# A change to a kernel

A Trainium2 kernel in raw Bass. Each change is traced through the code before it is run; then its result is given, and at the end why.

## The inputs

From the reference program:

~~~python
kernel_name = 'mk_xattn_ffn_d1_seqx_r8_1b0d84'
~~~

The reference program's inputs, by name, type and shape:

~~~text
x: float32 [64, 64, 256]
ctx_2048: float32 [64, 64, 256]
mask_BxSx4224_bf0: bool [64, 64, 528]
L0_xattn_wq: float32 [256, 256]
L0_xattn_wk: float32 [256, 256]
L0_xattn_wv: float32 [256, 256]
L0_xattn_wo: float32 [256, 256]
L0_ffn_router_weight: float32 [32, 256]
L0_ffn_w_gate: float32 [32, 256, 96]
L0_ffn_w_up: float32 [32, 256, 96]
L0_ffn_w_down: float32 [32, 96, 256]
L0_ffn_sw_gate: float32 [256, 512]
L0_ffn_sw_up: float32 [256, 512]
L0_ffn_sw_down: float32 [512, 256]
L0_ffn_sgate_w: float32 [256, 1]
~~~

## The kernel

This version passes the check below. Parts that the changes do not touch are left out, as marked.

~~~python
from contextlib import ExitStack
import numpy as np
import concourse.bass as bass
from concourse import mybir
ALU = mybir.AluOpType
ACT = mybir.ActivationFunctionType
AXIS = mybir.AxisListType
F32 = mybir.dt.float32
F32R = mybir.dt.float32r
BF16 = mybir.dt.bfloat16
F16 = mybir.dt.float16
I32 = mybir.dt.int32
U32 = mybir.dt.uint32
P = 128
D = 256
DC = D // P
SEQ = 64
EXPERTS = 32
TOP = 4
F = 96
FS = 512
QUARTER = 32
EPS = 1e-5
SCALE = 1.0 / 16.0
ROW = D + 2 * TOP
RING = 6
STAGED = 12
BLOCK_SCATTERS = 2 * TOP
def build_xattn_moe(nc, x, ctx, ctx_t, wq_t, wk_t, wv_t, wo_t, router_t, w_gate_up, w_down,
                    sw_gate_up, sw_down, sent, returned, out):
    tokens = x.shape[0]
    tiles = tokens // P
    blocks = tiles // 2
    slot_tiles = (tokens * TOP + QUARTER * EXPERTS) // P
    whole_tiles = (tokens * TOP - (P - QUARTER) * EXPERTS) // P
    mixed_tiles = slot_tiles - whole_tiles
    columns = whole_tiles + 4 * mixed_tiles
    pairs = slot_tiles // 2
    groups = tokens // 512
    GT = 4
    FB = FS // P
    EARLY = 3
    SENT_A_STEP = 6
    FIRST_SENT = 7
    HEADS = 4
    DOWNS = 4
    YR = 4
    FIRST_MIXED = 3
    LEAD = 2 * FIRST_MIXED
    assert blocks >= STAGED and pairs % 4 == 0 and tokens * TOP == tiles * P * TOP
    assert whole_tiles == LEAD + 3 * mixed_tiles + 2 and EARLY * 512 >= 4 * 2 * DC * F
    x_v = x.rearrange("(t p) d -> p t d", p=P)
    ctx_v = ctx.rearrange("(q k) d -> k q d", k=SEQ)
    ctx_t_v = ctx_t.rearrange("(c p) t -> p c t", p=P)
    out_v = out.rearrange("(t p) d -> p t d", p=P)
    sent_head = sent[0:EXPERTS * tokens].rearrange("(e r) w -> r e w", r=tokens)[0:P]
    returned_v = returned[P * slot_tiles:P * slot_tiles + tokens * TOP].rearrange("(t p k) d -> p t k d", p=P, k=TOP)
    with ExitStack() as stack:
        def sb(name, shape, dt=F32):
            return stack.enter_context(nc.sbuf_tensor(name, shape, dt))
        def sem(name):
            return stack.enter_context(nc.semaphore(name))
        def under(*parts):
            with ExitStack() as passing:
                return [passing.enter_context(nc.sbuf_tensor(name, [P, words], dt))
                        for name, words, dt in parts]
        def by_chunk(which, n=0):
            return which[:, n * DC * D:(n + 1) * DC * D].rearrange("p (c e) -> p c e", c=DC)
        def by_tile(which, n=0):
            return which[:, n * 2 * D:(n + 1) * 2 * D].rearrange("p (j d) -> p j d", j=2)
# ... lines 71 to 77 left out
        ident_r = sb("ident_r", [P, P], F32R)
# ... lines 79 to 114 left out
            arena2[0:EXPERTS, 1024 + columns * n:1024 + columns * n + columns] for n in range(8))
        tile_named = arena2[:, 1024:1024 + columns]
        row_of = arena2[:, 1024 + columns:1024 + 2 * columns].bitcast(I32)
        expert_of = arena2[:, 1024 + 2 * columns:1024 + 3 * columns].bitcast(I32)
        tile_row = arena[F:P, 0:columns].bitcast(I32)
        tile_expert = arena[F:P, columns:2 * columns].bitcast(I32)
        loaded_all, = under(("loaded", STAGED * 2 * ROW, F32R))
        rows = sb("rows", [P, STAGED, 2, ROW])
        staged_r = loaded_all[:, :].rearrange("p (u s w) -> p u s w", u=STAGED, s=2)
        loaded = staged_r[:, 0:RING, :, :]
        no_row = rows[:, STAGED - 1, 0, :]
        stats = sb("stats", [P, 2, 6])
        moments = sb("moments", [P, 2, 2])
        rstd = sb("rstd", [P, 4])
        h_stats = sb("h_stats", [P, 2, 6])
        h_moments = sb("h_moments", [P, 2, 2])
        var_eps = sb("var_eps", [P, 4])
# ... lines 132 to 141 left out
        top_idx = [sb(f"top_idx{n}", [P, 2, 8], U32) for n in range(2)]
# ... lines 143 to 147 left out
        place_no = sb("place_no", [P, tiles, TOP])
        before = sb("before", [P, P], F16)
# ... lines 150 to 176 left out
        psum = [stack.enter_context(nc.psum_tensor(f"bank{i}", [P, 512], F32)) for i in range(8)]
        b_t, b_q, b_k, b_v, b_s, b_p, b_o, b_y = psum
# ... lines 179 to 183 left out
        ends_view = b_p[0:EXPERTS, 404:406]
        total_view = b_p[0:EXPERTS, 408:409]
        from_view, new_view = b_p[:, 0:columns], b_p[:, columns:2 * columns]
        gt_banks = (b_t, b_p)
        gu_views = [bank[:, 0:4 * F].rearrange("p (s f) -> p s f", s=2) for bank in (b_q, b_o)]
        down_banks = (b_k, b_y)
        gate_banks, up_banks, sum_banks = (b_q, b_s), (b_v, b_k), (b_y, b_o)
        drain_gates, drain_ups, drain_sums = (b_k, b_t), (b_v, b_s), (b_o, b_q)
        S = {n: sem(n) for n in (
            "consts", "dve_consts", "no_rows", "shared_w", "expert_w", "down_w",
            "x_stats", "x_moments", "x_var", "rstd_ready", "xn_ready", "xnt_psum", "xnt_ready", "xnt_lo_ready",
            "w_hi_ready", "w_lo_ready",
            "q_psum", "qt_ready", "k_psum", "kt_ready", "v_psum", "v_ready",
# ... lines 197 to 206 left out
            "sg_psum", "su_psum", "silu_ready", "shared_act", "shared_psum", "unit_psum", "shared_added",
            "pick_step", "first_gates", "out_done")}
        w_in = [sem(f"{w}_in") for w in ("wq", "wk", "wv", "wo", "router")]
        x_in = [sem(f"x_in{u}") for u in range(2)]
        ctx_in = [sem(f"ctx_in{u}") for u in range(2)]
        ctxt_in = [sem(f"ctxt_in{u}") for u in range(2)]
        rows_sent = [sem(f"rows_sent{u}") for u in range(STAGED)]
        tile_in = [sem(f"tile_in{u}") for u in range(RING)]
        down_sent = [sem(f"down_sent{u}") for u in range(DOWNS)]
        picked_in = [sem(f"picked_in{u}") for u in range(YR)]
        AMID, BEHIND = EARLY, EARLY + 1
        POOL_CONSTS = 17
        IDENT_MADE = 5
        WARMING = 24
        GATED = 2 * GT
        WARMING_ON = 3
        DVE_CONSTS = 2
        MARK = {"diffs": 1, "padded": 8, "from": 31, "gate_den": 35}
        def wait(eng, name, count):
            if count > 0:
                eng.wait_ge(S[name], count)
        def drained(n):
            return range(2 * (n - blocks), 2 * (n - blocks) + 2)
        def there(b):
            return 0 <= b < blocks
        def tile_of(t):
            return resid[:, t, :]
        def unit_after(pair):
            k = (pair - 4) // 5
            return k if (pair - 4) % 5 == 0 and 0 <= k < 2 * FB + GT else None
        def mixed(pair):
            return (pair - FIRST_MIXED) % 2 == 0 and 0 <= (pair - FIRST_MIXED) // 2 < mixed_tiles
        def mixed_until(pair):
            return min(max((pair - FIRST_MIXED) // 2 + 1, 0), mixed_tiles)
        def column_of(pair):
            return 2 * pair + 3 * mixed_until(pair - 1)
        def tile_loads(pair):
            return sum(5 if mixed(p) else 2 for p in range(pair % RING, pair + 1, RING))
        def quarter(q):
            return slice(QUARTER * q, QUARTER * q + QUARTER)
        def sums_until(g):
            return g - (1 if g > AMID else 0)
        TURNS = ((0, 1, 0, 3), (1, 1, 0, 3), (1, 1, 0, 2), (1, 1, 1, 0))
        assert len(TURNS) == groups - BEHIND and sum(map(sum, TURNS)) == tiles // 2
        def weighed_by(g, f):
            done = sum(map(sum, TURNS[:max(g - BEHIND, 0)]))
            return done + (sum(TURNS[g - BEHIND][:f + 1]) if g >= BEHIND else 0)
        block = stack.enter_context(nc.Block())
        @block.sync
        def _(sp):
            def load_x(b):
                u, n = b % 2, b // 2
                if n > 0:
                    sp.wait_ge(x_in[u], 16 * n)
                sp.dma_start(resid[:, 2 * b:2 * b + 2, :], x_v[:, 2 * b:2 * b + 2, :]) \
                    .then_inc(x_in[u], 16)
            def load_ctx_t(b):
                wait(sp, "scores_psum", b - 1)
                sp.dma_start(ctxt_sb[b % 2], ctx_t_v[:, :, 256 * b:256 * b + 256]) \
                    .then_inc(ctxt_in[b % 2], 16)
            def load_ctx(b):
                wait(sp, "o_psum", b - 1)
                sp.dma_start(values[b % 2][0:SEQ, :, :], ctx_v[:, 4 * b:4 * b + 4, :]).then_inc(ctx_in[b % 2], 16)
            def load_experts(n):
                e = EXPERTS // blocks
                sp.dma_start(w_gu[:, :, e * n:e * n + e, :], w_gate_up[:, :, e * n:e * n + e, :]) \
                    .then_inc(S["expert_w"], 16)
            load_x(0)
            for n in range(-2, blocks):
# ... lines 276 to 281 left out
                if 1 <= n <= HEADS:
                    if n == 1:
                        sp.wait_ge(S["consts"], POOL_CONSTS)
                    e = EXPERTS // HEADS
                    sp.dma_start(sent_head[:, e * n - e:e * n, :],
                                 no_row.unsqueeze(1).broadcast_to([P, e, ROW])).then_inc(S["no_rows"], 16)
                if n in (3, 4):
                    c = n - 3
                    sp.dma_start(ws_gu[:, c, :], sw_gate_up[:, c, :]).then_inc(S["shared_w"], 16)
                if n == 5:
                    sp.dma_start(ws_d[:, :, :], sw_down).then_inc(S["shared_w"], 16)
                if n > HEADS:
                    load_experts(n - HEADS - 1)
            for n in range(blocks - HEADS - 1, blocks):
                load_experts(n)
            sp.wait_ge(S["y_psum"], blocks)
            sp.dma_start(w_dn, w_down).then_inc(S["down_w"], 16)
            sp.wait_ge(S["tables_ready"], 5)
            for u in range(STAGED):
                sp.wait_ge(rows_sent[u], 16 * BLOCK_SCATTERS * len(range(u, blocks, STAGED)))
            for pair in range(pairs):
                u = pair % RING
                first, size = column_of(pair), QUARTER if mixed(pair) else P
                _, at = nc.values_load_multi_w_load_instructions(
                    tile_row[0:1, first:first + (5 if mixed(pair) else 2)], engines=[mybir.EngineType.SP],
                    min_val=0, max_val=EXPERTS * tokens - size,
                    skip_runtime_bounds_check_because="a tile's first row is a row of an expert's "
                                                      "region, at most its count less a tile on")
                wait(sp, "gt_psum", pair - RING + 1)
                wait(sp, "back_ready", (pair - RING) // 2 + 1)
                for q in range(P // size):
                    sp.dma_start(loaded[size * q:size * q + size, u, 0, :].bitcast(F32), sent[bass.ds(at[q], size), :]) \
                        .then_inc(tile_in[u], 16)
                sp.dma_start(loaded[:, u, 1, :].bitcast(F32), sent[bass.ds(at[P // size], P), :]).then_inc(tile_in[u], 16)
            sp.wait_ge(S["down_psum"], pairs)
            for u in range(DOWNS):
                sp.wait_ge(down_sent[u], 32 * (pairs // DOWNS))
            for i in range(tiles // 2):
                wait(sp, "pick_step", 2 * TOP * (i - YR + 1))
                sp.dma_start(picked[i % YR], returned_v[:, 2 * i:2 * i + 2, :, :]) \
                    .then_inc(picked_in[i % YR], 16)
            sp.wait_ge(S["pick_step"], TOP * tiles)
            for t in range(tiles - GT, tiles):
                sp.wait_ge(S["shared_added"], t + 1)
                sp.dma_start(out_v[:, t, :], tile_of(t)).then_inc(S["out_done"], 16)
            sp.wait_ge(S["out_done"], 16 * (groups - 1 + GT))
        @block.gpsimd
        def _(pool):
# ... lines 330 to 332 left out
            pool.memset(upto[:, :], 1.0).then_inc(c, 1)
            pool.memset(no_row, 0.0).then_inc(c, 1)
            pool.wait_ge(c, 4)
            pool.affine_select(out=ident[:, :], in_=ident[:, :], compare_op=ALU.not_equal, fill=1.0,
# ... lines 337 to 360 left out
            def inverse_roots(n):
                first, last = (0 if there(n + 2) else 2), (4 if there(n - 3) else 2)
                if first < last:
                    wait(pool, "x_var", min(n + 3, blocks))
                    wait(pool, "h_var_s", n - 2)
                    wait(pool, "xn_ready", min(n + 2, blocks))
                    wait(pool, "hn_ready", n - 3)
                    pool.tensor_tensor(rstd[:, first:last], var_eps[:, first:last], neg_half[:, first:last],
                                       ALU.pow).then_inc(S["rstd_ready"], 1)
                    roots_made[0] += 1
            sends = [(b, j, k) for b in range(blocks) for j in range(2) for k in range(TOP)]
            sent_now = [0]
            breaths = [0]
            def send():
                b, j, k = sends[sent_now[0]]
                sent_now[0] += 1
                u = b % STAGED
                if b == 0:
                    pool.wait_ge(S["no_rows"], 16 * HEADS)
                wait(pool, "numbered", b + 1)
                wait(pool, "named_ready", b + 1)
                wait(pool, "slot_ready", b + 1)
                pool.indirect_dma_start(
                    out=sent,
                    out_offset=bass.IndirectOffsetOnAxis(ap=slot[:, 2 * b + j, k:k + 1], axis=0),
                    in_=rows[:, u, j, :], in_offset=None).then_inc(rows_sent[u], 16)
            def breathe(times):
                for _ in range(times):
                    wait(pool, "breath", breaths[0] - len(pause) + 1)
                    pool.memset(pause[breaths[0] % len(pause)][:, :], 0.0).then_inc(S["breath"], 1)
                    breaths[0] += 1
            def may_send(n):
                return sent_now[0] < len(sends) and sends[sent_now[0]][0] <= n
            for n in range(-2, blocks + 5):
                if FIRST_SENT <= n < blocks:
                    wait(pool, "xnt_ready", n + 1)
                for _ in range(SENT_A_STEP if n < blocks else 2 * SENT_A_STEP):
                    if may_send(n - FIRST_SENT):
                        send()
                inverse_roots(n)
            while sent_now[0] < len(sends):
                send()
                breathe(3)
            for pair in range(pairs):
                u = pair % DOWNS
                wait(pool, "back_ready", pair // 2 + 1)
                wait(pool, "down_ready", pair + 1)
                for s in range(2):
                    t = 2 * pair + s
                    if s == 1:
                        wait(pool, "act_e_ready", min(pair + 6, pairs))
                    pool.indirect_dma_start(
                        out=returned,
                        out_offset=bass.IndirectOffsetOnAxis(ap=back[:, t:t + 1], axis=0),
                        in_=down_e[u][:, s, :], in_offset=None).then_inc(down_sent[u], 16)
        @block.scalar
        def _(act):
# ... lines 418 to 421 left out
            act.wait_ge(S["consts"], IDENT_MADE)
            act.copy(ident_r[:, :], ident[:, :]).then_inc(S["rounded"], 1)
            for place in (xn_r, o_sb_r):
                act.copy(place.rearrange("p j (c q) -> p (j c) q", c=DC),
                         ident[:, :].unsqueeze(1).broadcast_to([P, 2 * DC, P])).then_inc(S["rounded"], 1)
            act.copy(probs_r, ident[:, :].unsqueeze(1).broadcast_to([P, 2, P])).then_inc(S["rounded"], 1)
            def weight_hi(n):
                act.wait_ge(w_in[n], 16)
                act.copy(w_hi[n], w_att[n]).then_inc(S["w_hi_ready"], 1)
            def shared_silu(g, f):
                wait(act, "shared_psum", sums_until(g))
                wait(act, "sg_psum", FB * g + f + 1)
                act.activation(act_t[:, f, :], gate_banks[f % 2][:, :], ACT.Silu) \
                    .then_inc(S["silu_ready"], 1)
            def drain_silu(part):
                wait(act, "sg_psum", part + 1)
                act.activation(act_t[:, part % FB, :], drain_gates[part % 2][:, :], ACT.Silu) \
                    .then_inc(S["silu_ready"], 1)
            weight_hi(0)
            weight_hi(1)
            def number(b):
                wait(act, "hn_ready", b + 1)
                act.copy(rows[:, b % STAGED, :, D + TOP:ROW], place_no[:, 2 * b:2 * b + 2, :]) \
                    .then_inc(S["numbered"], 1)
            def name(b):
                wait(act, "top_idx_ready", b + 1)
                act.activation(rows[:, b % STAGED, :, D:D + TOP], top_idx[b % 2][:, :, 0:TOP].bitcast(I32),
                               ACT.Identity, bias=one[:, :]).then_inc(S["named_ready"], 1)
            for n in range(-1, blocks + 5):
                if there(n - 1):
                    b = n - 1
                    wait(act, "v_psum", b + 1)
                    for h in range(2):
# ... lines 455 to 457 left out
                if there(n - 5):
                    b = n - 5
                    wait(act, "logits_psum", b + 1)
                    wait(act, "pos_psum", b)
                    act.copy(logits[:, 2 * b:2 * b + 2, :], logit_view).then_inc(S["logits_ready"], 1)
                if there(n - 1):
                    b = n - 1
# ... lines 465 to 470 left out
                if there(n - 2):
                    wait(act, "o_psum", n - 1)
                    act.copy(o_sb.rearrange("p j d -> p (j d)"), b_o[:, :]).then_inc(S["o_ready"], 1)
                if there(n - 5):
                    number(n - 5)
# ... lines 476 to 480 left out
                if there(n):
                    wait(act, "k_psum", n + 1)
                    act.copy(kt.rearrange("p c t -> p (c t)"), b_k[:, :]).then_inc(S["kt_ready"], 1)
                if there(n - 1):
                    wait(act, "probst_psum", n)
# ... lines 486 to 500 left out
                if there(n - 2):
                    wait(act, "ot_psum", n - 1)
                    wait(act, "y_psum", n - 2)
                    act.copy(ot_hi.rearrange("p c t -> p (c t)"), b_q[:, :]).then_inc(S["ot_ready"], 1)
                if there(n + 1):
                    wait(act, "v_psum", n + 1)
                    wait(act, "xnt_psum", n + 2)
                    act.copy(xnt_hi.rearrange("p c t -> p (c t)"), b_t[:, :]).then_inc(S["xnt_ready"], 1)
                    if n == -1:
                        weight_hi(2)
# ... lines 511 to 518 left out
            def expert_gt(pair):
                wait(act, "gu_psum", pair - 1)
                wait(act, "gt_psum", pair + 1)
                act.copy(gt[pair % 2].rearrange("p s c q -> p (s c q)"), gt_banks[pair % 2][:, :]) \
                    .then_inc(S["gt_ready"], 1)
            def expert_silu(pair):
                wait(act, "act_et_psum", pair - 1)
                wait(act, "gu_psum", pair + 1)
                act.activation(act_e[pair % 2], gu_views[pair % 2][:, :, 0:F], ACT.Silu) \
                    .then_inc(S["gate_e_ready"], 1)
            copied_e = {}
            def experts_to_copy(pair):
                first = column_of(pair)
                more = 7 if mixed(pair + 2) else 0
                _, values = nc.values_load_multi_w_load_instructions(
                    tile_expert[0:1, first:first + 4 + more], engines=[mybir.EngineType.Activation],
                    min_val=0, max_val=EXPERTS - 1,
                    skip_runtime_bounds_check_because="a tile's first row over the rows of a region "
                                                      "is the number of an expert")
                copied_e[pair], copied_e[pair + 2] = values[0:4], values[7:11]
            def copy_gate_up(pair):
                if pair == FIRST_MIXED:
                    act.wait_ge(S["su_psum"], FB * EARLY)
                    act.wait_ge(S["expert_w"], 16 * blocks)
                wait(act, "gu_psum", pair - 1 if pair > FIRST_MIXED else 0)
                for q in range(4):
                    last = act.copy(gu_copy[:, q, :, :],
                                    w_gu[:, :, bass.ds(copied_e[pair][q], 1), :]
                                    .rearrange("p c e f -> p c (e f)"))
                last.then_inc(S["gu_copied"], 1)
            def copy_down(pair):
                if pair == FIRST_MIXED:
                    act.wait_ge(S["down_w"], 16)
                wait(act, "down_psum", pair - 1 if pair > FIRST_MIXED else 0)
                for q in (2, 3):
                    last = act.copy(dn_copy[:, q, :], w_dn[:, bass.ds(copied_e[pair][q], 1), :]
                                    .rearrange("f e d -> f (e d)"))
                last.then_inc(S["dn_copied_act"], 1)
# ... lines 557 to 573 left out
            def store(g):
                act.wait_ge(S["pick_step"], TOP * GT * (g + 1))
                act.wait_ge(S["shared_added"], GT * (g + 1))
                act.dma_start(out_v[:, GT * g:GT * (g + 1), :], resid[:, GT * g:GT * (g + 1), :]) \
                    .then_inc(S["out_done"], 16)
# ... lines 579 to 590 left out
        def _(pe):
            pe.wait_ge(S["consts"], IDENT_MADE)
            def warm(times):
                for n in range(times):
                    pe.transpose(b_y[:, P * (n % 4):P * (n % 4) + P], ident[:, :], ident[:, :])
# ... lines 596 to 598 left out
            def three_products(out_view, column, stationary, moving, late_sem=None, count=0):
                terms = [(0, 0), (0, 1), (1, 0)] if column else [(0, 0), (1, 0), (0, 1)]
                for n, (s_part, m_part) in enumerate(terms):
                    if n == 2 and late_sem is not None:
                        wait(pe, late_sem, count)
                    for c in range(DC):
                        last = pe.matmul(out_view, stationary(s_part, c), moving(m_part, c),
                                         start=(n == 0 and c == 0), stop=(n == 2 and c == DC - 1))
                return last
            def shared_products(g, f, bank, first_column, done):
                at = first_column + P * f
                for c in range(DC):
                    last = pe.matmul(bank[:, :], ws_gu[:, c, at:at + P],
                                     hnt[:, c, 512 * g:512 * g + 512],
                                     start=(c == 0), stop=(c == DC - 1))
                last.then_inc(S[done], 1)
            def shared_gate(g, f):
                wait(pe, "silu_ready", FB * g + f - 1)
                shared_products(g, f, gate_banks[f % 2], 0, "sg_psum")
            def shared_up(g, f):
                wait(pe, "shared_act", FB * g + f - 1)
                shared_products(g, f, up_banks[f % 2], FS, "su_psum")
            def shared_gate_up(g, f):
                shared_gate(g, f)
                shared_up(g, f)
            def last_down(g):
                wait(pe, "shared_added", GT * g)
                for f in range(FB):
                    wait(pe, "shared_act", FB * g + f + 1)
                    for t in range(GT):
                        last = pe.matmul(sum_banks[t // 2][:, 256 * (t % 2):256 * (t % 2) + 256],
                                         act_t[:, f, P * t:P * t + P], ws_d[:, f, :],
                                         start=(f == 0 and t % 2 == 0),
                                         stop=(f == FB - 1 and t % 2 == 1))
                        if f == FB - 1 and t % 2 == 1:
                            last.then_inc(S["shared_psum"], 1)
            def shared_down(g):
                wait(pe, "shared_added", GT * g)
                for f in range(FB):
                    wait(pe, "shared_act", FB * g + f + 1)
                    for t in range(GT):
                        last = pe.matmul(sum_banks[t // 2][:, 256 * (t % 2):256 * (t % 2) + 256],
                                         act_t[:, f, P * t:P * t + P], ws_d[:, f, :],
                                         start=(f == 0 and t % 2 == 0),
                                         stop=(f == FB - 1 and t % 2 == 1))
                last.then_inc(S["shared_psum"], 1)
            def drain_down(g):
                for f in range(FB):
                    wait(pe, "shared_act", FB * g + f + 1)
                    for t in range(GT):
                        last = pe.matmul(drain_sums[t // 2][:, 256 * (t % 2):256 * (t % 2) + 256],
                                         act_t[:, f, P * t:P * t + P], ws_d[:, f, :],
                                         start=(f == 0 and t % 2 == 0),
                                         stop=(f == FB - 1 and t % 2 == 1))
                last.then_inc(S["shared_psum"], 1)
            def projection(b, n, bank, name):
                w = (w_hi[n], w_lo[n])
                if b == 0:
                    pe.wait_ge(S["w_lo_ready"], n + 1)
                wait(pe, "xnt_ready", b + 1)
                for m in range(DC):
                    last = three_products(bank[:, 256 * m:256 * m + 256], False,
                                          lambda part, c: w[part][:, c, P * m:P * m + P],
                                          lambda part, c: (xnt_hi, xnt_lo)[part][:, c, :],
                                          "xnt_lo_ready", b + 1)
                last.then_inc(S[name], 1)
            for n in range(-1, blocks + 5):
# ... lines 666 to 718 left out
                if there(n - 4):
                    b = n - 4
                    wait(pe, "hn_ready", b + 1)
                    wait(pe, "attended", min(b + 2, blocks))
                    for c in range(DC):
                        for j in range(2):
                            at = 256 * c + P * j
                            last = pe.transpose(b_y[:, at:at + P].bitcast(F32R),
                                                staged_r[:, b % STAGED, j, P * c:P * c + P], ident_r[:, :])
                    last.then_inc(S["hnt_psum"], 1)
                if there(n - 2):
                    b = n - 2
                    wait(pe, "o_ready", b + 1)
                    wait(pe, "qt_ready", min(n + 1, blocks))
                    for c in range(DC):
# ... lines 734 to 794 left out
                if n == blocks + 4:
                    wait(pe, "shared_added", GT)
                    shared_down(1)
                if there(n - 5):
# ... lines 799 to 805 left out
                    pe.matmul(pos_bank, ones_h[:, :], taken[u][:, :, :].rearrange("p j e -> p (j e)"),
                              start=False, stop=True).then_inc(S["pos_psum"], 1)
            wait(pe, "taken_ready", 2 * blocks)
            wait(pe, "pos_read", blocks)
# ... lines 810 to 828 left out
            def expert_transpose(pair, halves=(0, 1)):
                u = pair % RING
                pe.wait_ge(tile_in[u], 16 * tile_loads(pair))
                wait(pe, "gt_ready", pair - 1)
                for s in halves:
                    for c in range(DC):
                        at = 256 * s + P * c
                        last = pe.transpose(gt_banks[pair % 2][:, at:at + P].bitcast(F32R),
                                            loaded[:, u, s, P * c:P * c + P], ident_r[:, :])
                if 1 in halves:
                    last.then_inc(S["gt_psum"], 1)
            def experts_of(pair):
                first = column_of(pair) + (4 if mixed(pair) else 0)
                _, values = nc.values_load_multi_w_load_instructions(
                    tile_expert[0:1, first:first + (1 if mixed(pair) else 2)], engines=[mybir.EngineType.PE],
                    min_val=0, max_val=EXPERTS - 1,
                    skip_runtime_bounds_check_because="a tile's first row over the rows of a region "
                                                      "is the number of an expert")
                return values
# ... lines 848 to 862 left out
                                             w_gu[:, c, bass.ds(e[s - 2 + len(e)], 1), :]
                                             .rearrange("p e f -> p (e f)"),
                                             start=(c == 0), stop=(c == DC - 1))
                last.then_inc(S["gu_psum"], 1)
            def expert_act_transpose(pair):
                wait(pe, "act_e_ready", pair + 1)
                wait(pe, "act_et_ready", pair)
                for s in range(2):
                    last = pe.transpose(b_v[0:F, P * s:P * s + P].bitcast(F32R),
                                        act_e_r[pair % 2][:, s, :], ident_r[:, :])
                last.then_inc(S["act_et_psum"], 1)
            def expert_down(pair, e):
                wait(pe, "down_ready", pair - 1)
                wait(pe, "act_et_ready", pair + 1)
                bank, act = down_banks[pair % 2], act_et[pair % 3]
                if mixed(pair):
                    wait(pe, "dn_copied_act", mixed_until(pair))
                    wait(pe, "dn_copied_dve", mixed_until(pair))
                for s in range(2):
                    if s == 0 and mixed(pair):
                        for q in range(4):
                            pe.matmul(bank[quarter(q), 0:D], act[:, 0, quarter(q)], dn_copy[:, q, :],
                                      start=True, stop=True, tile_position=(0, QUARTER * q))
                    else:
                        last = pe.matmul(bank[:, D * s:D * s + D], act[:, s, :],
                                         w_dn[:, bass.ds(e[s - 2 + len(e)], 1), :].rearrange("p e d -> p (e d)"),
                                         start=True, stop=True)
                last.then_inc(S["down_psum"], 1)
            def shared_unit(k):
                g, f, t = AMID, k // 2, k - 2 * FB
                if t >= 0:
                    wait(pe, "shared_act", FB * g + FB)
                    wait(pe, "shared_added", GT * g + t)
                    for f in range(FB):
                        last = pe.matmul(b_s[:, 0:256], act_t[:, f, P * t:P * t + P], ws_d[:, f, :],
# ... lines 898 to 910 left out
            expert_up(0, e[0])
            pe.wait_ge(S["shared_added"], GT * EARLY)
            for pair in range(pairs):
                ahead = pair + 2 < pairs
# ... lines 915 to 924 left out
                    shared_unit(unit_after(pair))
            expert_act_transpose(pairs - 1)
            expert_down(pairs - 3, e[pairs - 3])
            pe.wait_ge(S["shared_added"], GT * BEHIND)
            shared_gate(BEHIND, 0)
            expert_down(pairs - 2, e[pairs - 2])
            shared_gate(BEHIND, 1)
            expert_down(pairs - 1, e[pairs - 1])
            shared_up(BEHIND, 0)
            pe.wait_ge(S["down_ready"], pairs - 1)
            shared_up(BEHIND, 1)
            pe.wait_ge(S["down_ready"], pairs)
            for g in range(BEHIND, groups):
                for f in range(2 if g == BEHIND else 0, FB):
# ... lines 939 to 944 left out
        def _(dve):
            dve.memset(first_exp[:, :], 0.0).then_inc(S["dve_consts"], 1)
            dve.memset(one[:, :], 1.0).then_inc(S["dve_consts"], 1)
            def row_stats(b, st, st_sem):
                for j in range(2):
                    last = dve.bn_stats(st[:, j, :], tile_of(2 * b + j))
                last.then_inc(S[st_sem], 1)
            def row_moments(b, st, st_sem, mo, mo_sem):
                wait(dve, st_sem, b + 1)
                for j in range(2):
                    last = dve.bn_aggr(mo[:, j, :], st[:, j, :])
                last.then_inc(S[mo_sem], 1)
            def roots_until(n):
                return n + 3
            def add_eps(b, mo, mo_sem, first, var_sem):
                wait(dve, mo_sem, b + 1)
                dve.tensor_scalar(var_eps[:, first:first + 2], mo[:, :, 1], EPS, None, ALU.add) \
                    .then_inc(S[var_sem], 1)
            def weight_lo(n):
                dve.wait_ge(S["w_hi_ready"], n + 1)
                dve.tensor_tensor(w_lo[n], w_att[n], w_hi[n].bitcast(F32), ALU.subtract) \
                    .then_inc(S["w_lo_ready"], 1)
            def normalize(b, mo, first, dst, done):
                for j in range(2):
                    last = dve.tensor_scalar(dst[:, j, 0:D], tile_of(2 * b + j), mo[:, j, 0:1],
                                             rstd[:, first + j:first + j + 1], ALU.subtract, ALU.mult)
                last.then_inc(S[done], 1)
            def shared_mul(g, f):
                wait(dve, "silu_ready", FB * g + f + 1)
                wait(dve, "su_psum", FB * g + f + 1)
                dve.tensor_tensor(act_t[:, f, :], up_banks[f % 2][:, :], act_t[:, f, :], ALU.mult) \
                    .then_inc(S["shared_act"], 1)
            def drain_mul(part):
                wait(dve, "silu_ready", part + 1)
                wait(dve, "su_psum", part + 1)
                place = act_t[:, part % FB, :]
                dve.tensor_tensor(place, drain_ups[part % 2][:, :], place, ALU.mult) \
                    .then_inc(S["shared_act"], 1)
            def drain_add(g):
                wait(dve, "shared_psum", g + 1)
                wait(dve, "first_gates", 3)
                for t in range(GT):
                    tile = tile_of(GT * g + t)
                    dve.scalar_tensor_tensor(
                        tile, drain_sums[t // 2][:, 256 * (t % 2):256 * (t % 2) + 256],
                        shared_gate[:, GT * g + t:GT * g + t + 1], tile, ALU.mult, ALU.add) \
                        .then_inc(S["shared_added"], 1)
            def shared_add(g):
                wait(dve, "shared_psum", sums_until(g) + 1)
                for t in range(GT):
                    if g == groups - 1 and t == 2:
                        dve.wait_ge(S["shared_psum"], sums_until(g) + 2)
                    tile = tile_of(GT * g + t)
                    dve.scalar_tensor_tensor(
                        tile, sum_banks[t // 2][:, 256 * (t % 2):256 * (t % 2) + 256],
                        shared_gate[:, GT * g + t:GT * g + t + 1], tile, ALU.mult, ALU.add) \
                        .then_inc(S["shared_added"], 1)
            for n in range(-2, blocks + 6):
# ... lines 1003 to 1009 left out
                if there(n):
                    if n == 0:
                        weight_lo(0)
                        weight_lo(1)
                    wait(dve, "xnt_ready", n + 1)
                    dve.tensor_tensor(xnt_lo.rearrange("p c t -> p (c t)"), b_t[:, :],
                                      xnt_hi.bitcast(F32).rearrange("p c t -> p (c t)"), ALU.subtract) \
# ... lines 1017 to 1022 left out
                    wait(dve, "probs_ready", b)
                    wait(dve, "scores_psum", b + 1)
                    dve.tensor_reduce(negmax[:, :], scores, AXIS.XY, ALU.max, negate=True) \
                        .then_inc(S["negmax_ready"], 1)
                if there(n - 4):
                    b = n - 4
                    u = b % STAGED
                    if b >= STAGED:
                        dve.wait_ge(rows_sent[u], 16 * BLOCK_SCATTERS * (b // STAGED))
                    elif b == STAGED - 1:
                        dve.wait_ge(S["no_rows"], 16 * HEADS)
                    wait(dve, "rstd_ready", roots_until(n - 1))
                    normalize(b, h_moments, 2, rows[:, u, :, :], "hn_ready")
                if n == blocks + 1:
                    wait(dve, "first_gates", 1)
                    dve.tensor_scalar(gate_den[:, 0:GATED], gate_den[:, 0:GATED], 1.0, None, ALU.add) \
# ... lines 1039 to 1134 left out
            def made_by(ins, mark=None):
                ins.then_inc(S["route_dve"], 1)
                made[0] += 1
                if mark is not None:
                    assert MARK[mark] == made[0], (mark, made[0])
                return made[0]
            def after(count):
                dve.wait_ge(S["route_dve"], count)
# ... lines 1143 to 1211 left out
            def in_place(table, lo, hi):
                return table[:, lo:hi].rearrange("p (g s) -> p g s", g=mixed_tiles)
# ... lines 1214 to 1236 left out
            def owned(place, news, lanes, names):
                return dve.scalar_tensor_tensor(place, news, lanes, names, ALU.is_gt, ALU.mult)
# ... lines 1239 to 1269 left out
            def expert_act(pair):
                wait(dve, "gate_e_ready", pair + 1)
                dve.tensor_tensor(act_e[pair % 2], gu_views[pair % 2][:, :, F:2 * F], act_e[pair % 2],
                                  ALU.mult).then_inc(S["act_e_ready"], 1)
            def expert_act_copy(pair):
                wait(dve, "down_psum", pair - 2)
                wait(dve, "act_et_psum", pair + 1)
                dve.tensor_copy(act_et[pair % 3].rearrange("p s q -> p (s q)"),
                                b_v[0:F, 0:2 * P]) \
                    .then_inc(S["act_et_ready"], 1)
            def expert_down_copy(pair):
                u = pair % DOWNS
                if pair >= DOWNS:
                    dve.wait_ge(down_sent[u], 32 * (pair // DOWNS))
                wait(dve, "down_psum", pair + 1)
                dve.tensor_copy(down_e[u].rearrange("p s d -> p (s d)"), down_banks[pair % 2][:, :]) \
                    .then_inc(S["down_ready"], 1)
# ... lines 1287 to 1312 left out
            def unit_add(t):
                wait(dve, "unit_psum", t + 1)
                tile = tile_of(GT * AMID + t)
                dve.scalar_tensor_tensor(tile, b_s[:, 0:256], shared_gate[:, GT * AMID + t:GT * AMID + t + 1],
                                         tile, ALU.mult, ALU.add).then_inc(S["shared_added"], 1)
            copied_e = {}
            def experts_to_copy(pair):
                first = column_of(pair)
                more = 7 if mixed(pair + 2) else 0
                _, values = nc.values_load_multi_w_load_instructions(
                    tile_expert[0:1, first:first + 2 + more], engines=[mybir.EngineType.DVE],
                    min_val=0, max_val=EXPERTS - 1,
                    skip_runtime_bounds_check_because="a tile's first row over the rows of a region "
                                                      "is the number of an expert")
                copied_e[pair], copied_e[pair + 2] = values[0:2], values[7:9]
            def copy_down(pair):
                if pair == FIRST_MIXED:
                    dve.wait_ge(S["down_w"], 16)
                wait(dve, "down_psum", pair - 1 if pair > FIRST_MIXED else 0)
                for q in (0, 1):
                    last = dve.tensor_copy(dn_copy[:, q, :], w_dn[:, bass.ds(copied_e[pair][q], 1), :]
                                           .rearrange("f e d -> f (e d)"))
                last.then_inc(S["dn_copied_dve"], 1)
            for pair in range(pairs):
# ... lines 1337 to 1353 left out
                if k is not None and k < 2 * FB and k % 2 == 1:
                    f = k // 2
                    wait(dve, "silu_ready", FB * AMID + f + 1)
                    wait(dve, "su_psum", FB * AMID + f + 1)
                    dve.tensor_tensor(act_t[:, f, :], b_s[:, :], act_t[:, f, :], ALU.mult) \
                        .then_inc(S["shared_act"], 1)
# ... lines 1360 to 1366 left out
            def weigh(i, g):
                wait(dve, "shared_added", GT * g)
                dve.wait_ge(picked_in[i % YR], 16 * (i // YR + 1))
                for k in range(TOP):
                    for j in range(2):
                        t = 2 * i + j
                        tile = tile_of(t)
                        if k > 0:
                            wait(dve, "pick_step", 2 * TOP * i + 2 * (k - 1) + j + 1)
                        dve.scalar_tensor_tensor(tile, picked[i % YR][:, j, k, :],
                                                 combine[:, t, k:k + 1], tile, ALU.mult, ALU.add) \
                            .then_inc(S["pick_step"], 1)
# ... lines 1379 to 1387 left out
_OUT = ((64, 64, 256), "float32")
def kernel(x, ctx_2048, mask_BxSx4224_bf0, L0_xattn_wq, L0_xattn_wk, L0_xattn_wv, L0_xattn_wo,
# ... lines 1390 to 1393 left out
    def laid(a):
        return np.ascontiguousarray(a)
# ... lines 1396 to 1398 left out
    experts, _, f = L0_ffn_w_gate.shape
# ... lines 1400 to 1410 left out
                                         np.asarray(L0_ffn_sgate_w)], axis=1)),
        "w_gate_up": laid(gu.reshape(experts, width // 128, 128, 2 * f).transpose(2, 1, 0, 3)),
        "w_down": laid(np.asarray(L0_ffn_w_down).transpose(1, 0, 2)),
        "sw_gate_up": laid(sgu.reshape(width // 128, 128, -1).transpose(1, 0, 2)),
        "sw_down": laid(np.asarray(L0_ffn_sw_down).reshape(-1, 128, width).transpose(1, 0, 2)),
    }
    nc = bacc.Bacc("TRN2", target_bir_lowering=False, num_devices=1, dynamic_dma_scratch_size=4096)
    args = {name: nc.dram_tensor(name, a.shape, mybir.dt.from_np(a.dtype), kind="ExternalInput").ap()
            for name, a in arrays.items()}
    tokens = xs.shape[0]
    sent = nc.dram_tensor("sent", (EXPERTS * tokens + P, ROW), F32, kind="Internal").ap()
    returned = nc.dram_tensor("returned", (2 * tokens * TOP + EXPERTS * P, width), F32, kind="Internal").ap()
    out = nc.dram_tensor("out", (tokens, width), F32, kind="ExternalOutput").ap()
# ... lines 1424 to 1427 left out
~~~

## The check

Each version is built for the chip and then run in the instruction-level simulator with its race detector on. The run must end, and the outputs must be finite and agree with the reference within bounds. A version can fail by a data race, a semaphore race, a deadlock, NaN or inf, wrong values, a read of memory that it has not written, or a refusal by the build. The simulator fills memory that was never written with NaN and refuses most reads of bytes that still belong to an earlier tile. The race detector takes semaphore waits and drains, with what follows from them, as order. Queue order serves between TensorE's matmuls and transposes, except in the row-tile case below; on another engine it does not order a compute instruction's write after an earlier compute instruction's read, whatever the distance. It also counts as data races, when nothing orders them, two engines on one PSUM bank and 32-partition quadrant, reads included; two matmuls from different row tiles of one tiling mode into one bank and quadrant; and two Pool instructions in which different Q7 cores both read or both write the same 16 partitions, the cores being counted from each operand's start partition. A wait on an engine's compute instruction covers its earlier compute instructions. Most reads of SBUF or PSUM bytes last written under another tensor's name are refused, padding included.

## Change 1, to the kernel above

~~~diff
--- before.py
+++ after.py
@@ -24,7 +24,6 @@
 SCALE = 1.0 / 16.0
 ROW = D + 2 * TOP
 RING = 6
-STAGED = 12
 BLOCK_SCATTERS = 2 * TOP
 def build_xattn_moe(nc, x, ctx, ctx_t, wq_t, wk_t, wv_t, wo_t, router_t, w_gate_up, w_down,
                     sw_gate_up, sw_down, sent, returned, out):
@@ -39,15 +38,14 @@
     groups = tokens // 512
     GT = 4
     FB = FS // P
-    EARLY = 3
-    SENT_A_STEP = 6
-    FIRST_SENT = 7
+    EARLY = 4
+    SENT_A_STEP = 7
     HEADS = 4
     DOWNS = 4
     YR = 4
     FIRST_MIXED = 3
     LEAD = 2 * FIRST_MIXED
-    assert blocks >= STAGED and pairs % 4 == 0 and tokens * TOP == tiles * P * TOP
+    assert blocks >= RING and pairs % 4 == 0 and tokens * TOP == tiles * P * TOP
     assert whole_tiles == LEAD + 3 * mixed_tiles + 2 and EARLY * 512 >= 4 * 2 * DC * F
     x_v = x.rearrange("(t p) d -> p t d", p=P)
     ctx_v = ctx.rearrange("(q k) d -> k q d", k=SEQ)
@@ -118,11 +116,10 @@
         expert_of = arena2[:, 1024 + 2 * columns:1024 + 3 * columns].bitcast(I32)
         tile_row = arena[F:P, 0:columns].bitcast(I32)
         tile_expert = arena[F:P, columns:2 * columns].bitcast(I32)
-        loaded_all, = under(("loaded", STAGED * 2 * ROW, F32R))
-        rows = sb("rows", [P, STAGED, 2, ROW])
-        staged_r = loaded_all[:, :].rearrange("p (u s w) -> p u s w", u=STAGED, s=2)
-        loaded = staged_r[:, 0:RING, :, :]
-        no_row = rows[:, STAGED - 1, 0, :]
+        (loaded_all,) = under(("loaded", RING * 2 * ROW, F32R))
+        rows = sb("rows", [P, RING, 2, ROW])
+        loaded = loaded_all[:, :].rearrange("p (u s w) -> p u s w", u=RING, s=2)
+        no_row = rows[:, RING - 1, 0, :]
         stats = sb("stats", [P, 2, 6])
         moments = sb("moments", [P, 2, 2])
         rstd = sb("rstd", [P, 4])
@@ -187,6 +184,7 @@
         gt_banks = (b_t, b_p)
         gu_views = [bank[:, 0:4 * F].rearrange("p (s f) -> p s f", s=2) for bank in (b_q, b_o)]
         down_banks = (b_k, b_y)
+        act_banks = (b_v, b_s)
         gate_banks, up_banks, sum_banks = (b_q, b_s), (b_v, b_k), (b_y, b_o)
         drain_gates, drain_ups, drain_sums = (b_k, b_t), (b_v, b_s), (b_o, b_q)
         S = {n: sem(n) for n in (
@@ -210,11 +208,11 @@
         x_in = [sem(f"x_in{u}") for u in range(2)]
         ctx_in = [sem(f"ctx_in{u}") for u in range(2)]
         ctxt_in = [sem(f"ctxt_in{u}") for u in range(2)]
-        rows_sent = [sem(f"rows_sent{u}") for u in range(STAGED)]
+        rows_sent = [sem(f"rows_sent{u}") for u in range(RING)]
         tile_in = [sem(f"tile_in{u}") for u in range(RING)]
         down_sent = [sem(f"down_sent{u}") for u in range(DOWNS)]
         picked_in = [sem(f"picked_in{u}") for u in range(YR)]
-        AMID, BEHIND = EARLY, EARLY + 1
+        AMID, BEHIND = groups, EARLY
         POOL_CONSTS = 17
         IDENT_MADE = 5
         WARMING = 24
@@ -232,8 +230,7 @@
         def tile_of(t):
             return resid[:, t, :]
         def unit_after(pair):
-            k = (pair - 4) // 5
-            return k if (pair - 4) % 5 == 0 and 0 <= k < 2 * FB + GT else None
+            return None
         def mixed(pair):
             return (pair - FIRST_MIXED) % 2 == 0 and 0 <= (pair - FIRST_MIXED) // 2 < mixed_tiles
         def mixed_until(pair):
@@ -246,7 +243,7 @@
             return slice(QUARTER * q, QUARTER * q + QUARTER)
         def sums_until(g):
             return g - (1 if g > AMID else 0)
-        TURNS = ((0, 1, 0, 3), (1, 1, 0, 3), (1, 1, 0, 2), (1, 1, 1, 0))
+        TURNS = ((0, 0, 1, 2), (1, 1, 1, 2), (1, 1, 1, 1), (1, 1, 1, 1))
         assert len(TURNS) == groups - BEHIND and sum(map(sum, TURNS)) == tiles // 2
         def weighed_by(g, f):
             done = sum(map(sum, TURNS[:max(g - BEHIND, 0)]))
@@ -297,8 +294,8 @@
             sp.wait_ge(S["y_psum"], blocks)
             sp.dma_start(w_dn, w_down).then_inc(S["down_w"], 16)
             sp.wait_ge(S["tables_ready"], 5)
-            for u in range(STAGED):
-                sp.wait_ge(rows_sent[u], 16 * BLOCK_SCATTERS * len(range(u, blocks, STAGED)))
+            for u in range(RING):
+                sp.wait_ge(rows_sent[u], 16 * BLOCK_SCATTERS * len(range(u, blocks, RING)))
             for pair in range(pairs):
                 u = pair % RING
                 first, size = column_of(pair), QUARTER if mixed(pair) else P
@@ -374,7 +371,7 @@
             def send():
                 b, j, k = sends[sent_now[0]]
                 sent_now[0] += 1
-                u = b % STAGED
+                u = b % RING
                 if b == 0:
                     pool.wait_ge(S["no_rows"], 16 * HEADS)
                 wait(pool, "numbered", b + 1)
@@ -392,11 +389,13 @@
             def may_send(n):
                 return sent_now[0] < len(sends) and sends[sent_now[0]][0] <= n
             for n in range(-2, blocks + 5):
-                if FIRST_SENT <= n < blocks:
-                    wait(pool, "xnt_ready", n + 1)
-                for _ in range(SENT_A_STEP if n < blocks else 2 * SENT_A_STEP):
-                    if may_send(n - FIRST_SENT):
+                for turn in range(SENT_A_STEP):
+                    if may_send(n - 7 if turn < 4 else n - 6):
                         send()
+                        if n > blocks:
+                            breathe(3)
+                        elif turn in (0, 3, 5):
+                            breathe(1)
                 inverse_roots(n)
             while sent_now[0] < len(sends):
                 send()
@@ -441,11 +440,11 @@
             weight_hi(1)
             def number(b):
                 wait(act, "hn_ready", b + 1)
-                act.copy(rows[:, b % STAGED, :, D + TOP:ROW], place_no[:, 2 * b:2 * b + 2, :]) \
+                act.copy(rows[:, b % RING, :, D + TOP:ROW], place_no[:, 2 * b:2 * b + 2, :]) \
                     .then_inc(S["numbered"], 1)
             def name(b):
                 wait(act, "top_idx_ready", b + 1)
-                act.activation(rows[:, b % STAGED, :, D:D + TOP], top_idx[b % 2][:, :, 0:TOP].bitcast(I32),
+                act.activation(rows[:, b % RING, :, D:D + TOP], top_idx[b % 2][:, :, 0:TOP].bitcast(I32),
                                ACT.Identity, bias=one[:, :]).then_inc(S["named_ready"], 1)
             for n in range(-1, blocks + 5):
                 if there(n - 1):
@@ -724,7 +723,7 @@
                         for j in range(2):
                             at = 256 * c + P * j
                             last = pe.transpose(b_y[:, at:at + P].bitcast(F32R),
-                                                staged_r[:, b % STAGED, j, P * c:P * c + P], ident_r[:, :])
+                                                loaded[:, b % RING, j, P * c:P * c + P], ident_r[:, :])
                     last.then_inc(S["hnt_psum"], 1)
                 if there(n - 2):
                     b = n - 2
@@ -866,9 +865,9 @@
                 last.then_inc(S["gu_psum"], 1)
             def expert_act_transpose(pair):
                 wait(pe, "act_e_ready", pair + 1)
-                wait(pe, "act_et_ready", pair)
+                wait(pe, "act_et_ready", pair - 1)
                 for s in range(2):
-                    last = pe.transpose(b_v[0:F, P * s:P * s + P].bitcast(F32R),
+                    last = pe.transpose(act_banks[pair % 2][0:F, P * s:P * s + P].bitcast(F32R),
                                         act_e_r[pair % 2][:, s, :], ident_r[:, :])
                 last.then_inc(S["act_et_psum"], 1)
             def expert_down(pair, e):
@@ -928,6 +927,7 @@
             pe.wait_ge(S["shared_added"], GT * BEHIND)
             shared_gate(BEHIND, 0)
             expert_down(pairs - 2, e[pairs - 2])
+            wait(pe, "act_et_ready", pairs)
             shared_gate(BEHIND, 1)
             expert_down(pairs - 1, e[pairs - 1])
             shared_up(BEHIND, 0)
@@ -1026,10 +1026,10 @@
                         .then_inc(S["negmax_ready"], 1)
                 if there(n - 4):
                     b = n - 4
-                    u = b % STAGED
-                    if b >= STAGED:
-                        dve.wait_ge(rows_sent[u], 16 * BLOCK_SCATTERS * (b // STAGED))
-                    elif b == STAGED - 1:
+                    u = b % RING
+                    if b >= RING:
+                        dve.wait_ge(rows_sent[u], 16 * BLOCK_SCATTERS * (b // RING))
+                    elif b == RING - 1:
                         dve.wait_ge(S["no_rows"], 16 * HEADS)
                     wait(dve, "rstd_ready", roots_until(n - 1))
                     normalize(b, h_moments, 2, rows[:, u, :, :], "hn_ready")
@@ -1275,7 +1275,7 @@
                 wait(dve, "down_psum", pair - 2)
                 wait(dve, "act_et_psum", pair + 1)
                 dve.tensor_copy(act_et[pair % 3].rearrange("p s q -> p (s q)"),
-                                b_v[0:F, 0:2 * P]) \
+                                act_banks[pair % 2][0:F, 0:2 * P]) \
                     .then_inc(S["act_et_ready"], 1)
             def expert_down_copy(pair):
                 u = pair % DOWNS
@@ -1414,7 +1414,7 @@
         "sw_gate_up": laid(sgu.reshape(width // 128, 128, -1).transpose(1, 0, 2)),
         "sw_down": laid(np.asarray(L0_ffn_sw_down).reshape(-1, 128, width).transpose(1, 0, 2)),
     }
-    nc = bacc.Bacc("TRN2", target_bir_lowering=False, num_devices=1, dynamic_dma_scratch_size=4096)
+    nc = bacc.Bacc("TRN2", target_bir_lowering=False, num_devices=1)
     args = {name: nc.dram_tensor(name, a.shape, mybir.dt.from_np(a.dtype), kind="ExternalInput").ap()
             for name, a in arrays.items()}
     tokens = xs.shape[0]
~~~

### Trace

1. Hunks in order.
 - `STAGED` goes; `EARLY` 3→4, `SENT_A_STEP` 6→7, `FIRST_SENT` goes, one assert changes.
 - `rows`/`loaded` become 6-slot rings, and `no_row` is slot 5.
 - `act_banks = (b_v, b_s)` is new.
 - `rows_sent` has 6 semaphores.
 - `AMID, BEHIND = groups, EARLY`; `unit_after` returns None; `TURNS` is new.
 - SP's scatter wait and Pool's `send` use `RING`.
 - Pool's loop loses the `xnt_ready` wait and gains `breathe` memsets.
 - ACT `number`/`name` and PE's `hnt` transpose use `b % RING`.
 - `expert_act_transpose` and `expert_act_copy` alternate two banks; the PE wait becomes `pair - 1`.
 - `wait(pe, "act_et_ready", pairs)` is added before `shared_gate(BEHIND, 1)`.
 - DVE's normalize wait uses `RING`.
 - `dynamic_dma_scratch_size=4096` goes.

2. Sizes: tokens 4096, tiles 32, blocks 16, groups 8, slot_tiles 136, whole 104, mixed 32, pairs 68. The asserts hold: 16 >= 6, 68 % 4 = 0, 104 = 6+96+2, 2048 >= 1536. `len(TURNS)` is 4 = 8−4, and its sum is 3+5+4+4 = 16 = tiles/2.

3. Space. `rows` shrinks by 6·2·264·4 = 12672 bytes a partition. The Trainium skill gives a DMA-descriptor scratch of 16 KiB; returning there from 4096 costs 12288. The net is 384 bytes freed. `under` releases `loaded` before `rows` is made; both are 6·2·264 words, so the overlay still matches.

4. Ring reuse. Does normalize of block 6 overwrite slot 0 before its readers end? It waits `rows_sent[0]` >= 16·8·1 = 128, all eight scatters of block 0. Block 12 waits 256. Each scatter waits `named_ready`, which follows top_idx, hence logits, hence the `hnt` transposes of that block. So PE's read of `loaded[:, b % RING]` and ACT's writes in `number`/`name` precede the reuse. Increments from block b+6 cannot come before its own normalize, so no other increment can meet the wait. `no_row` is slot 5: normalize of block 5 waits `no_rows` 64, which is 16·HEADS. SP's final waits are for 3,3,3,3,2,2 blocks, covering 16.

5. Can the smaller ring deadlock? Pool trips:
 - n=6: turns 4–6 send 3.
 - n=7: sends through 10.
 - n=8: 17. n=9: 24. n=10: 31, then seven a step.
 - DVE step n normalizes n−4 and needs block n−10.
 - Step 10 needs 8 sends, there after Pool step 7. Step 15 needs 48; Pool step 13 reaches 52. Step 19 needs 80; Pool step 18 reaches 87.
 
 DVE's printed root wait, `roots_until(n - 1)` = n+2, is Pool's step n−1, and Pool's `hn_ready` n−3 at step n is DVE's step n. Blocks up to n−6 are now sent at step n, one step nearer the slots than before. The slot computation and the other normalize's root wait are left out, so a tighter cycle there cannot be excluded; the printed waits form none.

6. `breathe` in the main loop. Each memset waits `breath` for `breaths - len(pause) + 1` before reusing a buffer, and the count carries to the tail. The same engine increments it once per memset. It closes. The removed `xnt_ready` wait was pacing: sends keep `numbered`, `named_ready` and `slot_ready`.

7. Two activation banks. Transpose of pair p writes `act_banks[p % 2]` after `act_et_ready` >= p−1. The bank's last reader is the copy of pair p−2, increment number p−1, so it is finished. At p=2 the wait is 1, the copy of pair 0; at p=67 it is 66. Reading b_v while PE writes b_s is two banks, which the skill's collision rule allows. `act_et[p % 3]` stays guarded by `down_psum` p−2. The operands are the same shape as before.

8. Who else uses b_s and b_v in the pair loop? b_s was the units' bank; `unit_after` now returns None, so the printed unit branch is dead. The early groups used b_s for gates or ups and b_v for ups; `pe.wait_ge(S["shared_added"], GT * EARLY)` = 16 precedes the loop. At the end, pair 67 uses b_s and pair 66 b_v. The added wait for 68 covers both before `shared_gate(BEHIND, 1)` writes b_s and `shared_up(BEHIND, 0)` writes b_v. b_q is free because `act_e_ready` 68 was waited for by the last transpose.

9. Group 3. Is it still computed? It was the unit group and must now be an early one. The early loops beyond groups 0 and 1 are left out. The printed waits are consistent with a loop to `EARLY`: `su_psum` 16 before `gu_copy`, `shared_added` 16, and `sums_until(g)` = g since no g exceeds 8. Group 3 then gives `shared_psum` 4 like any other. If the hidden loops were written with a constant, the count would stop at 12 and hang; nothing printed says so.

10. `TURNS`. Cumulative pairs of tiles are 3, 8, 12, 16. For g=5, i=3..7 lie in groups 1..3, covered by `shared_added` 20. For g=6, i=8..11 are groups 4 and 5, covered by 24. For g=7, i=12,13 are group 6, covered by 28; i=14,15 are group 7, not yet added.

11. Does the new `weigh(15, 7)` at f=3 race `shared_add(7)` on tiles 30 and 31? Both run on DVE, and the skill says a same-engine read after write needs a semaphore. Formerly i=15 was at f=2, before the last `shared_mul`. That mul's `shared_act` 32 leads through PE to `shared_psum`, covering the earlier weigh. Now it is covered if the weigh precedes the f=3 mul, or if a `pick_step` wait stands before the add. The order is in the left-out lines 1379–1387. This stays open as the chief doubt. The value itself is right in either order, since both terms are added, as long as the one has finished before the other reads the tile.

12. Output order: the stores wait `pick_step` and `shared_added` for all their tiles, so the altered turns do not expose an unfinished tile.

13. Weighing. No printed line yields a certain fault. Possible ones, most serious first: the unseen order around `weigh(15, 7)` (a data race), then the early loop for group 3 and the unseen slot step (a hang). The riskiest printed access is PE's write into b_s at the end, closed by `wait(pe, "act_et_ready", pairs)`. The ring, space, bank and count changes agree with one another, so the forecast is a pass with those doubts.

Verdict before the run: it passes the check (chance of passing: 66 in 100).

### Result

The version passed the check. It also gave the right result on a Trainium2 chip.

## Why change 1 passed

A near version failed with a data race:

~~~text
PsumBankConflict: PSUM bank conflict (core 0): PE WRITE(bank4) and the earlier DVE READ(bank4) both use PSUM bank 4, partitions 0-31, and nothing orders them: the earlier instruction is DVE instruction #976 and engine PE is only synchronized with DVE instructions through #975.
Prior Instruction I-15419 : DVE TensorCopy wait:S[act_et_psum]>=68 out=[dt.float32@slot_prod_set:[[256, 96], [1, 256]]] in=[dt.float32@bank4_set:[[512, 96], [1, 256]]]  update:S[act_et_ready]++1
[cut]
~~~

From that version to this one (the hunks that bear on the fault; 13 others are left out):

~~~diff
--- before.py
+++ after.py
@@ -929,4 +928,5 @@
             shared_gate(BEHIND, 0)
             expert_down(pairs - 2, e[pairs - 2])
+            wait(pe, "act_et_ready", pairs)
             shared_gate(BEHIND, 1)
             expert_down(pairs - 1, e[pairs - 1])
~~~

The change makes PE and DVE alternate over `act_banks = (b_v, b_s)`, so the last pair, 67, is transposed into and copied out of b_s (bank4). Right after the pair loop PE reuses that bank: `shared_gate(BEHIND, 1)` writes `gate_banks[1]`, also b_s. Before it, `expert_down(pairs - 2, ...)` waits only for `act_et_ready` 67, the copy of pair 66. The line that keeps it right is `wait(pe, "act_et_ready", pairs)`, 68, which is the copy of pair 67.

The near version lacks that line. Its message gives the earlier reader as a DVE TensorCopy waiting `act_et_psum` >= 68 on bank4, which is pair 67's copy, with PE ordered only through DVE #975 and the copy at #976. The PE writer is cut off; it is likely `shared_gate(BEHIND, 1)`.

In the kernel before the change every copy read b_v, so that gate met no copy in b_s; b_v's next writer, `shared_up(BEHIND, 0)`, follows `expert_down(pairs - 1, ...)`, which waits for 68. The deciding rule, that two engines may not touch one PSUM bank and quadrant unordered, is stated by the message and agrees with the Trainium skill's PSUM page. Within the loop, `wait(pe, "act_et_ready", pair - 1)` guards each bank.

The trace in hindsight. The forecast was right. Step 8 decided it: it placed pair 67 in b_s and named the wait for 68 ahead of `shared_gate(BEHIND, 1)`, and step 7's count of pair - 1 holds for the loop. The recounted send totals 3, 10, 17, 24, 31, 52 and 87 agree, as do the 384 bytes and the turns 3, 8, 12, 16. Steps 5, 9 and 11 left doubts on left-out lines: the slot cycle, group 3's early loop, and the order of `weigh(15, 7)` against `shared_add(7)`. The simulator run shows no deadlock and no reported race there; the chip run gave the right result.

To carry over. When a per-pair PSUM bank is split into two alternating banks, check the first writer after the loop for each bank against that bank's last reader, because a wait that covered the single bank may come one instruction too late for the second.
